# A change to a kernel

A Trainium2 kernel in Tile. Each change is traced through the code before it is run; then its result is given, and at the end why.

## The inputs

From the reference program:

~~~python
kernel_name = 'mk_decoder_preln_d2_seqx_r8_a07fb5'
~~~

The reference program's inputs, by name, type and shape:

~~~text
x: float32 [1, 1024, 128]
ctx_768: float32 [1, 6404, 96]
L0_attn_w_q: float32 [128, 128]
L0_attn_w_k: float32 [128, 128]
L0_attn_w_v: float32 [128, 128]
L0_attn_w_o: float32 [128, 128]
L0_xattn_wq: float32 [128, 128]
L0_xattn_bq: float32 [128]
L0_xattn_wk: float32 [96, 128]
L0_xattn_bk: float32 [128]
L0_xattn_wv: float32 [96, 128]
L0_xattn_bv: float32 [128]
L0_xattn_wo: float32 [128, 128]
L0_xattn_bo: float32 [128]
L0_ffn_rw1: float32 [128, 512]
L0_ffn_rb1: float32 [512]
L0_ffn_rw2: float32 [512, 8]
L0_ffn_rb2: float32 [8]
L0_ffn_W1: float32 [8, 128, 512]
L0_ffn_b1: float32 [8, 512]
L0_ffn_W2: float32 [8, 512, 128]
L0_ffn_b2: float32 [8, 128]
L1_attn_Wq: float32 [128, 128]
L1_attn_bq: float32 [128]
L1_attn_Wdown: float32 [128, 32]
L1_attn_bdown: float32 [32]
L1_attn_Wup: float32 [32, 256]
L1_attn_bup: float32 [256]
L1_attn_Wout: float32 [128, 128]
L1_attn_bout: float32 [128]
L1_xattn_w_q: float32 [128, 1024]
L1_xattn_w_kv: float32 [96, 2048]
L1_xattn_w_out: float32 [1024, 128]
L1_xattn_b_out: float32 [128]
L1_ffn_Wg: float32 [128, 8]
L1_ffn_bg: float32 [8]
L1_ffn_W1: float32 [8, 128, 512]
L1_ffn_W2: float32 [8, 512, 128]
L1_ffn_W3: float32 [8, 128, 512]
~~~

## The kernel

This version passes the check below. Parts that the changes do not touch are left out, as marked.

~~~python
from collections import deque
from contextlib import ExitStack
import numpy as np
import concourse.bass as bass
import concourse.tile as tile
from concourse import mybir
from concourse.masks import make_identity
FP = mybir.dt.float32
FPR = mybir.dt.float32r
BF = mybir.dt.bfloat16
I32 = mybir.dt.int32
AF = mybir.ActivationFunctionType
ALU = mybir.AluOpType
AX = mybir.AxisListType
PSUM = bass.MemoryType.PSUM
DRAM = bass.MemoryType.DRAM
T = 1024
TH = 512
E = 128
H = 16
HP = 8
DH = 8
SK = 6404
NKT = 51
CTX = 96
NE = 8
FF = 512
NC = FF // 128
EPS = 1e-5
D_LO = 1e-26
D_HI = 1e30
VW = 168
NFLAG = 32
ISQ8 = float(1.0 / np.sqrt(np.float32(8.0)))
NEG = -3.0e38
def ktile(j, s):
    return min(128, s - 128 * j)
class Task:
    def __init__(self, gen):
        self.gen, self.done = gen, False
    def step(self):
        if not self.done:
            try:
                next(self.gen)
            except StopIteration:
                self.done = True
    def finish(self):
        while not self.done:
            self.step()
class Decoder:
    def __init__(self, tc, io, out, exact_max, flags=None):
        self.tc, self.nc, self.io, self.out = tc, tc.nc, io, out
        self.exact = exact_max
        self.flags = flags
        self.nflag = 0
        self.pre = "g_" if exact_max else "f_"
        self.tasks = deque()
    def pool(self, ctx, name, bufs=1, **kw):
        if "space" not in kw:
            kw["reuse_waits"] = "tile"
        return ctx.enter_context(self.tc.tile_pool(name=self.pre + name, bufs=bufs, **kw))
    def mm(self, out, lhsT, rhs, start=True, stop=True, **kw):
        self.nc.tensor.matmul(out=out, lhsT=lhsT, rhs=rhs, start=start, stop=stop, **kw)
    def sc(self, name="sc"):
        return self.ps.tile([128, 2, 512], FP, name=name, tag="sc")
    def bank(self, name="acc"):
        return self.pa.tile([128, 512], FP, name=name, tag="acc")
    def wk(self, i, name, dtype=FP):
        return self.wkp.tile([128, TH], dtype, name=name, tag=f"s{i}")
    def spawn(self, gen):
        t = Task(gen)
        self.tasks.append(t)
        return t
    def tick(self, n=1):
        for _ in range(n):
            while self.tasks and self.tasks[0].done:
                self.tasks.popleft()
            if self.tasks:
                self.tasks[0].step()
    def need(self, *tasks):
        for t in tasks:
            t.finish()
    def run(self):
        with ExitStack() as ctx:
            self.setup(ctx)
            with ExitStack() as cr:
                with ExitStack() as cb:
                    self.open_l0(cb)
                    with ExitStack() as cq:
                        self.open_a0(cq)
                        pre = [Task(self.a0_pre(h)) for h in range(2)]
                        kv0 = [Task(self.k0_steps()), Task(self.v0_steps())]
                        pre[0].step()
                        self.init_l0()
                        self.need(pre[0])
                        self.load_ops(self.a0, 0, TH, 0)
                        self.need(pre[1])
                        self.load_ops(self.a0, 0, TH, 4)
                        self.tasks.extend(kv0)
                        self.attend8(0, TH, True, self.a0, tick=1, lag=2,
                                     ahead=lambda: self.load_ops(self.a0, 1, T, 0))
                        self.need(kv0[0])
                        pre = Task(self.chain(self.tail8(0, self.a0), self.x0_pre(0)))
# ... lines 104 to 135 left out
    def chain(self, *gens):
        for g in gens:
            yield from g
    def pause(self, n):
        for _ in range(n):
            yield
    def store(self, h):
        self.nc.sync.dma_start(
            out=self.out.rearrange("o (t p) d -> p (o t) d", p=128)[:, 4 * h:4 * h + 4, :], in_=self.x[h])
    def setup(self, ctx):
# ... lines 146 to 150 left out
        self.wkp = self.pool(ctx, "wk", bufs=1)
# ... lines 152 to 154 left out
        self.xT = [None, None]
        self.xn = [None, None]
        xin = self.io["x"].rearrange("o (t p) d -> p (o t) d", p=128)
        for h in range(2):
            self.x[h] = self.xp.tile([128, 4, E], FP, name="x", tag=f"x{h}")
            (nc.sync if h == 0 else nc.scalar).dma_start(out=self.x[h], in_=xin[:, 4 * h:4 * h + 4, :])
        self.ident = c.tile([128, 128], FP, name="ident")
        make_identity(nc, self.ident)
        self.ones = c.tile([128, 128], FP, name="ones")
        nc.vector.memset(self.ones, 1.0)
        self.onesb = c.tile([128, 128], BF, name="onesb")
        nc.vector.memset(self.onesb, 1.0)
        self.mhalf = c.tile([128, 4], FP, name="mhalf")
        nc.vector.memset(self.mhalf, -0.5)
        self.half = c.tile([128, 1], FP, name="half")
        nc.vector.memset(self.half, 0.5)
        bf = c.tile([128, H, DH], FP, name="blkf")
# ... lines 172 to 176 left out
        self.blk = c.tile([128, 128], BF, name="blk")
        nc.vector.tensor_copy(self.blk, bf.rearrange("p h d -> p (h d)"))
        self.half2 = c.tile([128, 32], BF, name="half2")
# ... lines 180 to 182 left out
    def new_flag(self):
        f = self.flags[:, self.nflag:self.nflag + 1]
        self.nflag += 1
        return f
    def bcast_row(self, pool, ap, n, name):
        t = pool.tile([128, n], FP, name=name)
        self.nc.sync.dma_start(out=t, in_=ap.rearrange("(o d) -> o d", o=1).broadcast_to([128, n]))
        return t
    def load(self, pool, name, shape, eng=None):
        t = pool.tile(shape, FP, name=name)
        (eng or self.nc.sync).dma_start(out=t, in_=self.io[name])
        return t
    def norm_steps(self, h):
        nc = self.nc
        x = self.x[h]
        st = self.lnp.tile([128, 4, 6], FP, name="ln_st", tag=f"st{h}")
        mv = self.lnp.tile([128, 4, 2], FP, name="ln_mv", tag=f"mv{h}")
        ve = self.lnp.tile([128, 4], FP, name="ln_ve", tag=f"ve{h}")
        rs = self.lnp.tile([128, 4], FP, name="ln_rs", tag=f"rs{h}")
        xn = self.lnp.tile([128, 4, E], FP, name="ln_xn", tag=f"xn{h}")
        xT = self.lnp.tile([128, TH], FP, name="ln_xT", tag=f"xT{h}")
        for t in range(4):
            nc.vector.bn_stats(out=st[:, t, :], in_=x[:, t, :])
        for t in range(4):
            nc.vector.bn_aggr(out=mv[:, t, :], in_=st[:, t, :])
        nc.gpsimd.tensor_scalar(ve, mv[:, :, 1], EPS, None, ALU.add)
        nc.gpsimd.tensor_tensor(rs, ve, self.mhalf, ALU.pow)
        yield
        for t in range(4):
            nc.vector.tensor_scalar(xn[:, t, :], x[:, t, :], mv[:, t, 0:1], rs[:, t:t + 1],
                                    ALU.subtract, ALU.mult)
        yield
        tp = self.sc("tp")
        for t in range(4):
            nc.tensor.transpose(tp[:, 0, 128 * t:128 * t + 128], xn[:, t, :], self.ident)
        nc.vector.tensor_copy(xT, tp[:, 0, :])
        self.xn[h], self.xT[h] = xn, xT
        yield
    def split3(self, dst, src, tmp):
        nc = self.nc
        nc.vector.tensor_copy(dst[:, 0, :], src)
        nc.vector.tensor_tensor(tmp, src, dst[:, 0, :], ALU.subtract)
        nc.vector.tensor_copy(dst[:, 1, :], tmp)
        nc.vector.tensor_tensor(dst[:, 2, :], tmp, dst[:, 1, :], ALU.subtract)
    def write_q(self, aug, q4):
        dma = self.nc.sync.dma_start
        dma(out=aug[:, 0:3, :], in_=q4[:, 0:3, :])
        dma(out=aug[:, 3:5, :], in_=q4[:, 0:2, :])
        dma(out=aug[:, 5:7, :], in_=q4[:, 0:4:3, :])
    def write_k(self, aug, k4, eng=None):
        dma = (eng or self.nc.sync).dma_start
        n = k4.shape[-1]
        dma(out=aug[:, 0:3, :], in_=k4[:, 0:1, :].broadcast_to([128, 3, n]))
        dma(out=aug[:, 3:5, :], in_=k4[:, 1:2, :].broadcast_to([128, 2, n]))
        dma(out=aug[:, 5:7, :], in_=k4[:, 2:4, :])
    def head_norms(self, src, n, dst):
        sq = self.wkp.tile([128, TH], BF, name="sq", tag="sq")
        self.nc.gpsimd.tensor_tensor(sq[:, 0:n], src, src, ALU.mult)
        t = self.sc("nm")
        self.mm(t[:, 0, 0:n], self.blk, sq[:, 0:n])
        self.nc.vector.tensor_reduce(dst, t[:, 0, 0:n], AX.X, ALU.max)
        return t[:, 0, 0:n]
    def shift_row(self, q2, qmx, kmx, dst):
        nc = self.nc
        s = [self.wkp.tile([128, 1], FP, name=f"sh{i}") for i in range(5)]
        nc.vector.tensor_scalar(s[0], qmx, 1e-30, None, ALU.max)
        nc.vector.tensor_tensor(s[1], kmx, s[0], ALU.mult)
        nc.vector.reciprocal(s[2], s[0])
        nc.vector.tensor_tensor(s[2], kmx, s[2], ALU.mult)
        nc.gpsimd.tensor_tensor(s[3], s[1], self.half, ALU.pow)
        nc.gpsimd.tensor_tensor(s[4], s[2], self.half, ALU.pow)
        nc.vector.tensor_scalar(s[3], s[3], -0.0625, None, ALU.mult)
        nc.vector.tensor_scalar(s[4], s[4], -0.0625, None, ALU.mult)
        nc.vector.tensor_scalar(dst, q2, s[4], s[3], ALU.mult, ALU.add)
    def q_steps(self, L, h, qT, kmx):
        nc = self.nc
        q4 = self.wkp.tile([128, 4, TH], BF, name="q4", tag="q4")
        tmp = self.wk(6, "tmp")
        self.split3(q4, qT, tmp)
        yield
        if self.exact:
            nc.vector.memset(q4[:, 3, :], 0.0)
        else:
            mq = self.wkp.tile([128, 1], FP, name="mq", tag="mq")
            q2 = self.head_norms(qT, TH, mq)
            yield
            self.shift_row(q2, mq, kmx, q4[:, 3, :])
        self.write_q(L["qa"][h], q4)
        yield
    def open_l0(self, ctx):
        nc, io = self.nc, self.io
        sp = self.pool(ctx, "l0")
        kp = self.pool(ctx, "l0_k")
        t2 = self.pool(ctx, "l0_t2", bufs=2)
        dp = self.pool(ctx, "l0_d", space=DRAM)
        self.ctxT = kp.tile([CTX + 1, SK], FP, name="ctxT")
        n = 4
        w = SK // n
        for i in range(n):
            (nc.gpsimd if i % 2 else nc.sync).dma_start(out=self.ctxT[:, i * w:(i + 1) * w],
                                                        in_=io["ctxT"][:, i * w:(i + 1) * w])
        Kt = [kp.tile([128, SK], BF, name=f"kt{i}") for i in range(2)]
        Qt = [kp.tile([128, 2, TH], BF, name=f"qt{i}") for i in range(2)]
        c = dict(t2=t2, K=Kt, sp=sp, loads=0)
        self.a0 = dict(c, name="a0", ops={}, batch=4)
        self.x0 = dict(c, name="x0", ops={}, batch=1, Q=Qt)
        for L, s in ((self.a0, T), (self.x0, SK)):
            L["ka"] = dp.tile([128, 7, s], BF, name=L["name"] + "_ka")
            L["qa"] = [dp.tile([128, 7, TH], BF, name=f"{L['name']}_qa{h}") for h in range(2)]
            L["od"] = [dp.tile([HP, 4, 32, TH], FP, name=f"{L['name']}_od{h}") for h in range(2)]
        if self.exact:
            self.gp = self.pool(ctx, "l0_g")
            self.gd = self.pool(ctx, "l0_gd", bufs=2, space=DRAM)
        w = self.load(sp, "a0_w", [128, 4, E], nc.scalar)
        self.kvw = self.load(sp, "x0_wkv", [CTX + 1, 2, E], nc.scalar)
        self.a0["w"], self.a0["wo"] = w, w[:, 3, :]
        self.a0["bo"] = None
        x0w = self.load(sp, "x0_w", [128, 2, E])
        self.x0["wq"], self.x0["wo"] = x0w[:, 0, :], x0w[:, 1, :]
        self.x0["bq"] = self.load(sp, "x0_bq", [128, 1])
        self.x0["bo"] = self.bcast_row(sp, io["x0_bo"], E, "x0_bo")
        self.a0["mx"] = [sp.tile([128, 2], FP, name=f"a0_mx{h}") for h in range(2)]
        self.x0["kmax"] = sp.tile([128, 16], FP, name="x0_kmax")
        self.a0["V"] = [sp.tile([128, 4, VW], FP, name=f"va{h}") for h in range(2)]
        self.V0 = sp.tile([128, NKT, VW], FP, name="V0")
    def open_a0(self, ctx):
        qp = self.pool(ctx, "a0_q")
        self.a0["Q"] = [qp.tile([128, 4, 2, TH], BF, name=f"qb{i}") for i in range(2)]
    def init_l0(self):
        nc = self.nc
        for i in range(2):
            nc.vector.memset(self.a0["Q"][i], 0.0)
            for b in (32, 96):
                nc.gpsimd.memset(self.a0["K"][i][b:b + 32, :], 0.0)
        for h in range(2):
            nc.gpsimd.memset(self.a0["V"][h], 1.0)
        for i in range(2):
            nc.gpsimd.memset(self.x0["Q"][i], 0.0)
        nc.gpsimd.memset(self.V0, 1.0)
    def v_view(self, V):
        return V[:, :, 0:144].rearrange("p t (h n) -> p t h n", n=9)[:, :, :, 0:8]
    def a0_pre(self, h):
        nc, L = self.nc, self.a0
        yield from self.norm_steps(h)
        xT, w = self.xT[h], L["w"]
        pj = self.sc("pj")
        for i in (1, 0):
            self.mm(pj[:, i, :], w[:, i, :], xT)
        c4 = L["t2"].tile([128, 2, 4, TH], BF, name="k4", tag="k4")
        r = L["t2"].tile([128, 2, TH], FP, name="kr", tag="kr", bufs=1)
        nc.scalar.copy(c4[:, :, 0, :], pj)
        nc.vector.tensor_tensor(r, pj, c4[:, :, 0, :], ALU.subtract)
        if not self.exact:
            sq = L["t2"].tile([128, 2, TH], BF, name="ksq", tag="ksq", bufs=1)
            nc.scalar.activation(sq, pj, AF.Square)
        yield
        nc.gpsimd.memset(c4[:, 1, 3, :], 1.0)
        nc.vector.tensor_copy(c4[:, :, 1, :], r)
        nc.vector.tensor_tensor(c4[:, :, 2, :], r, c4[:, :, 1, :], ALU.subtract)
        self.write_k(L["ka"][:, :, TH * h:TH * h + TH], c4[:, 1], nc.gpsimd)
        yield
        if self.exact:
            nc.vector.memset(c4[:, 0, 3, :], 0.0)
        else:
            nm = self.sc("nm")
            for i in (1, 0):
                self.mm(nm[:, i, :], self.blk, sq[:, i, :])
            mx = L["mx"][h]
            nc.vector.tensor_reduce(mx, nm, AX.X, ALU.max)
            if h:
                nc.vector.tensor_tensor(mx[:, 1:2], L["mx"][0][:, 1:2], mx[:, 1:2], ALU.max)
            self.shift_row(nm[:, 0, :], mx[:, 0:1], mx[:, 1:2], c4[:, 0, 3, :])
        self.write_q(L["qa"][h], c4[:, 0])
        yield
        pv = self.sc("pv")
        for t in range(4):
            self.mm(pv[:, 0, 128 * t:128 * t + 128], xT[:, 128 * t:128 * t + 128], w[:, 2, :])
        nc.scalar.copy(self.v_view(L["V"][h]), pv[:, 0, :].rearrange("p (t h d) -> p t h d", t=4, d=DH))
        yield
    def k0_steps(self):
        nc, L = self.nc, self.x0
        w = self.kvw
        nch = (SK + T - 1) // T
        for c in range(nch):
            n = min(T, SK - T * c)
            sl = slice(T * c, T * c + n)
            pj = self.sc("pk").rearrange("p a b -> p (a b)")
            for q in range(0, n, 512):
                e = min(n, q + 512)
                self.mm(pj[:, q:e], w[:, 0, :], self.ctxT[:, T * c + q:T * c + e])
            k4 = L["t2"].tile([128, 4, T], BF, name="k4", tag="k4")
            r = L["t2"].tile([128, T], FP, name="kr", tag="kr", bufs=1)
            nc.scalar.copy(k4[:, 0, 0:n], pj[:, 0:n])
            nc.gpsimd.memset(k4[:, 3, 0:n], 1.0)
            yield
            nc.vector.tensor_tensor(r[:, 0:n], pj[:, 0:n], k4[:, 0, 0:n], ALU.subtract)
            if not self.exact:
                sq = L["t2"].tile([128, T], BF, name="ksq", tag="ksq", bufs=1)
                nc.gpsimd.tensor_tensor(sq[:, 0:n], k4[:, 0, 0:n], k4[:, 0, 0:n], ALU.mult)
            yield
            nc.vector.tensor_copy(k4[:, 1, 0:n], r[:, 0:n])
            nc.vector.tensor_tensor(k4[:, 2, 0:n], r[:, 0:n], k4[:, 1, 0:n], ALU.subtract)
            self.write_k(L["ka"][:, :, sl], k4[:, :, 0:n])
            yield
            if not self.exact:
                t = self.sc("nm").rearrange("p a b -> p (a b)")
                for q in range(0, n, 512):
                    e = min(n, q + 512)
                    self.mm(t[:, q:e], self.blk, sq[:, q:e])
                nc.vector.tensor_reduce(L["kmax"][:, c:c + 1], t[:, 0:n], AX.X, ALU.max)
        if not self.exact:
            km = L["sp"].tile([128, 1], FP, name="x0_km")
            nc.vector.tensor_reduce(km, L["kmax"][:, 0:nch], AX.X, ALU.max)
            L["km"] = km
    def v0_steps(self):
        nc, w = self.nc, self.kvw
        vv = self.v_view(self.V0)
        for j0 in range(0, NKT, 4):
            pv = self.sc("pv")
            js = range(j0, min(j0 + 4, NKT))
            for j in js:
                kw = ktile(j, SK)
                self.mm(pv[0:kw, 0, 128 * (j - j0):128 * (j - j0) + 128], self.ctxT[:, 128 * j:128 * j + kw],
                        w[:, 1, :])
            full = sum(ktile(j, SK) == 128 for j in js)
            pr = pv[:, 0, :].rearrange("p (t h d) -> p t h d", t=4, d=DH)
            eng = nc.vector.tensor_copy if (j0 // 4) % 2 else nc.scalar.copy
            if full:
                eng(vv[:, j0:j0 + full], pr[:, 0:full])
            if full < len(js):
                kw = ktile(js[-1], SK)
                eng(vv[0:kw, js[-1]], pr[0:kw, full])
            yield
    def x0_pre(self, h):
        nc, L = self.nc, self.x0
        yield from self.norm_steps(h)
        pj = self.sc("pj")
        self.mm(pj[:, 0, :], L["wq"], self.xT[h])
        qT = self.wk(4, "qT")
        nc.vector.tensor_scalar(qT, pj[:, 0, :], L["bq"], None, ALU.add)
        yield
        yield from self.q_steps(L, h, qT, L.get("km"))
    def load_ops(self, L, h, s, p):
        if (h, p) in L["ops"]:
            return L["ops"][(h, p)]
        dma = self.nc.sync.dma_start
        kr = L["ka"].rearrange("p g n -> (p g) n")
        qr = L["qa"][h].rearrange("p g n -> (p g) n")
        i = L["loads"] % 2
        L["loads"] += 1
        Kt, Qt = L["K"][i], L["Q"][i]
        n = L["batch"]
        for hh in range(2):
            b = slice(64 * hh, 64 * hh + 56)
            if n == 1:
                r = slice(56 * (2 * p + hh), 56 * (2 * p + hh) + 56)
                dma(out=Qt[b, hh, :], in_=qr[r, :])
                dma(out=Kt[b, 0:s], in_=kr[r, 0:s])
            else:
                r = slice(112 * p, 112 * (p + n))
                q4 = qr[r, :].rearrange("(a c r) n -> c r a n", c=2, r=56)[hh]
                k4 = kr[r, 0:s].rearrange("(a c r) n -> c r a n", c=2, r=56)[hh]
                dma(out=Qt[b, :, hh, :], in_=q4)
                dma(out=Kt[b, 0:n * s].rearrange("r (a n) -> r a n", a=n), in_=k4)
        for k in range(n):
            L["ops"][(h, p + k)] = (Kt[:, k * s:(k + 1) * s], Qt if n == 1 else Qt[:, k])
        return L["ops"][(h, p)]
    def attend8(self, h, s, causal, L, tick=1, lag=1, ahead=None):
        nc = self.nc
        nk = (s + 127) // 128
        if L["name"] == "x0":
            Vt = lambda j: (self.V0, j)
        else:
            Vt = lambda j: (L["V"][j // 4], j % 4)
        groups = [(p, [j for j in (j0, j0 + 1) if j < nk]) for p in range(HP) for j0 in range(0, nk, 2)]
        npg = (nk + 1) // 2
        lastj = [max(j for j in range(nk) if j % 2 == r) for r in range(2)]
        accs, P = {}, {}
        def fetch(p):
            if p < HP:
                return self.load_ops(L, h, s, p)
            if ahead is not None:
                ahead()
        def offset(j):
            return max(0, 128 * j - TH * h) if causal else 0
        def scores(i):
# ... lines 469 to 472 left out
            for j in js:
# ... lines 474 to 477 left out
                t = P[(i, j)] = self.pp.tile([128, 2, TH], FP, name="P", tag="P")
# ... lines 479 to 486 left out
        def pv(i):
# ... lines 488 to 491 left out
            for hh in range(2):
                for j in js:
                    kw = ktile(j, s)
                    off = offset(j) if j >= 2 else 0
                    g = 32 * (2 * hh + j % 2)
                    c = 9 * (2 * p + hh)
                    V, jj = Vt(j)
                    self.mm(a[g:g + 32, off:TH], V[0:kw, jj, c:c + 32], P[(i, j)][0:kw, hh, off:TH],
# ... lines 500 to 502 left out
            if i % npg == npg - 1:
                ae = L["t2"].tile([128, TH], FP, name="ae", tag="ae")
# ... lines 505 to 515 left out
    def tail8(self, h, L):
# ... lines 517 to 537 left out
        xn = self.xp.tile([128, 4, E], FP, name="x", tag=f"x{h}")
# ... lines 539 to 543 left out
    def check_den(self, den, lo, hi):
        if self.exact:
            return
        nc = self.nc
        a, b = self.wk(6, "ck_a"), self.wk(7, "ck_b")
        nc.gpsimd.tensor_scalar(a, den, lo, None, ALU.is_ge)
        nc.gpsimd.tensor_scalar(b, den, hi, None, ALU.is_le)
        nc.gpsimd.tensor_tensor(a, a, b, ALU.mult)
        nc.vector.tensor_reduce(self.new_flag(), a, AX.X, ALU.min)
    def max_rows8(self, h, s, causal, Kt, Qt):
        nc = self.nc
        for hh in range(2):
            b = 64 * hh
            m = self.gp.tile([128, 4], FP, name="mx")
            for t in range(4):
                lim = TH * h + 128 * (t + 1) if causal else s
                nch = (lim + 1023) // 1024
                mc = self.gp.tile([128, 8], FP, name="mc")
                for c in range(nch):
                    w = min(1024, lim - 1024 * c)
                    sc = self.sc().rearrange("p a b -> p (a b)")
                    for q in range(0, w, 512):
                        ww = min(512, w - q)
                        self.mm(sc[:, q:q + ww], Qt[b:b + 56, hh, 128 * t:128 * t + 128],
                                Kt[b:b + 56, 1024 * c + q:1024 * c + q + ww])
                    src = sc
                    if causal:
                        src = self.gp.tile([128, 1024], FP, name="msb")
                        nc.scalar.copy(src[:, 0:w], sc[:, 0:w])
                        nc.gpsimd.affine_select(out=src[:, w - 128:w], in_=src[:, w - 128:w], pattern=[[-1, 128]],
                                                compare_op=ALU.is_ge, fill=NEG, base=0, channel_multiplier=1)
                    nc.vector.tensor_reduce(mc[:, c:c + 1], src[:, 0:w], AX.X, ALU.max)
                nc.vector.tensor_reduce(m[:, t:t + 1], mc[:, 0:nch], AX.X, ALU.max)
            self.neg_rows(self.gp, self.gd, m, [Qt[b + 7 * i + 6:b + 7 * i + 7, hh, :] for i in range(3)])
    def neg_rows(self, pool, dpool, m, dst):
        nc = self.nc
        nm = pool.tile([128, 4], FP, name="nm_a")
        tmp = pool.tile([128, 4], FP, name="nm_t")
        s3 = pool.tile([128, 3, 4], BF, name="nm_b")
        f3 = pool.tile([128, 3, 4], FP, name="nm_f")
        nc.vector.tensor_scalar(nm, m, -1.0, None, ALU.mult)
        self.split3(s3, nm, tmp)
        nc.vector.tensor_copy(f3, s3)
        tp = self.sc("nmp")
        nc.tensor.transpose(tp[0:12, 0, 0:128], f3.rearrange("p a b -> p (a b)"), self.ident)
        tb = pool.tile([12, 128], BF, name="nm_o")
        nc.vector.tensor_copy(tb, tp[0:12, 0, 0:128])
        d = dpool.tile([12, 128], BF, name="nm_d")
        nc.sync.dma_start(out=d, in_=tb)
        for i in range(3):
            nc.sync.dma_start(out=dst[i], in_=d[4 * i:4 * i + 4, :].rearrange("(o b) n -> o (b n)", o=1))
    def gates(self, pool, lg, bias, tri):
        nc = self.nc
        sh = [128, 4, NE, NE]
        s3 = [128, 4, NE]
        s = pool.tile(s3, FP, name="g_s")
        nc.vector.tensor_tensor(s, lg, bias.unsqueeze(1).broadcast_to(s3), ALU.add)
        gt = pool.tile(sh, FP, name="g_gt")
        ge = pool.tile(sh, FP, name="g_ge")
# ... lines 603 to 608 left out
        rk = pool.tile(s3, FP, name="g_rk")
        nc.vector.tensor_reduce(rk, gt, AX.X, ALU.add)
        m = pool.tile([128, 4], FP, name="g_m")
        nc.vector.tensor_reduce(m, s, AX.X, ALU.max)
        d = pool.tile(s3, FP, name="g_d")
        nc.vector.tensor_tensor(d, s, m.unsqueeze(2).broadcast_to(s3), ALU.subtract)
        ex = pool.tile(s3, FP, name="g_e")
        nc.scalar.activation(ex, d, AF.Exp)
        nc.vector.scalar_tensor_tensor(ex, rk, 1.5, ex, ALU.is_lt, ALU.mult)
        dn = pool.tile([128, 4], FP, name="g_dn")
        nc.vector.tensor_reduce(dn, ex, AX.X, ALU.add)
        rd = pool.tile([128, 4], FP, name="g_rd")
        nc.vector.reciprocal(rd, dn)
        g = pool.tile(s3, FP, name="gate")
        nc.vector.tensor_tensor(g, ex, rd.unsqueeze(2).broadcast_to(s3), ALU.mult)
        return g
    def tri_mask(self, pool):
        nc = self.nc
        t = pool.tile([128, NE, NE], FP, name="tri")
        nc.gpsimd.memset(t, 1.0)
        nc.gpsimd.affine_select(out=t, in_=t, pattern=[[1, NE], [-1, NE]], compare_op=ALU.is_gt, fill=0.0,
                                base=0, channel_multiplier=0)
        return t
    def gate_T(self, pool, g):
        gp = self.sc("gT")
        for t in range(4):
            self.nc.tensor.transpose(gp[0:NE, 0, 128 * t:128 * t + 128], g[:, t, :], self.ident)
        gT = pool.tile([NE, TH], FP, name="gateT")
        self.nc.vector.tensor_copy(gT, gp[0:NE, 0, :])
        return gT
    def open_ffn0(self, ctx):
        io = self.io
        kw = dict(side="right")
        wp = self.pool(ctx, "f0_w", **kw)
        F = self.f0 = dict(we=self.pool(ctx, "f0_we", bufs=3, **kw), e={})
# ... lines 644 to 651 left out
    def open_ffn0_rest(self, ctx):
        F = self.f0
        F["hp"] = self.pool(ctx, "f0_h", bufs=2, side="right")
        F["tp"] = self.pool(ctx, "f0_t", side="right")
    def expert0(self, hf, e):
        F = self.f0
        if e >= NE:
            hf, e = hf + 1, e - NE
        if hf < 2 and (hf, e) not in F["e"]:
            t = F["e"][(hf, e)] = F["we"].tile([128, 2, FF], FP, name="we", tag="we")
            self.nc.sync.dma_start(out=t[:, 0, :], in_=self.io["f0_W1"][e])
            self.nc.sync.dma_start(out=t[:, 1, :].rearrange("p (c d) -> p c d", d=E),
                                   in_=self.io["f0_W2"][e].rearrange("(c p) d -> p c d", p=128))
        return F["e"].get((hf, e))
    def ffn0(self, hf, rate):
        nc, F = self.nc, self.f0
        xT, bb, tp = self.xT[hf], F["bb"], F["tp"]
        def hidden(w, bcol):
            h = F["hp"].tile([128, NC, TH], FP, name="h", tag="h")
            for c in range(0, NC, 2):
                pj = self.sc("h")
                for i in range(2):
                    self.mm(pj[:, i, :], w[:, 128 * (c + i):128 * (c + i) + 128], xT)
                for i in range(2):
                    b = bb[:, bcol + c + i:bcol + c + i + 1]
                    nc.scalar.activation(h[:, c + i, :], pj[:, i, :], AF.Relu, bias=b)
                self.tick(rate)
            return h
# ... lines 680 to 686 left out
        xn = self.xp.tile([128, 4, E], FP, name="x", tag=f"x{hf}")
        ys = {}
        def expert(e):
            h = hs.pop(e)
            y = self.bank("y").rearrange("p (t d) -> p t d", d=E)
            w2 = self.expert0(hf, e)[:, 1, :].rearrange("p (c d) -> p c d", d=E)
            for t in range(4):
                for c in range(NC):
                    self.mm(y[:, t, :], h[:, c, 128 * t:128 * t + 128], w2[:, c, :],
                            start=c == 0, stop=c == NC - 1)
            ys[e] = y
        def add(e):
            y = ys.pop(e)
            for t in range(4):
                nc.vector.scalar_tensor_tensor(xn[:, t, :], y[:, t, :], g[:, t, e:e + 1], xn[:, t, :],
                                               ALU.mult, ALU.add)
# ... lines 703 to 719 left out
    def open_attn1(self, ctx):
        io = self.io
        wp = self.pool(ctx, "a1_w")
        A = self.a1 = dict(wp=wp)
        A["tp"] = self.pool(ctx, "a1_t", bufs=1)
        A["bp"] = self.pool(ctx, "a1_b", bufs=1)
        A["lp"] = self.pool(ctx, "a1_l")
        for nme, shp in (("a1_wq", [128, 256]), ("a1_bq", [1, 256]), ("a1_wd", [128, 32]), ("a1_wu", [33, 384]),
                         ("a1_bd", [32, 1]), ("a1_rope", [128, 8, 2, DH]), ("a1_wo", [128, E])):
            A[nme] = self.load(wp, nme, shp)
        A["bo"] = self.bcast_row(wp, io["a1_bo"], E, "a1_bo")
    def attn1(self, hf):
# ... lines 732 to 734 left out
        xT = self.xT[hf]
        base = A["lp"].tile([128, 4, E], FP, name="xb")
        nc.gpsimd.tensor_tensor(base, self.x[hf], A["bo"].unsqueeze(1).broadcast_to([128, 4, E]), ALU.add)
        lat = A["lp"].tile([33, TH], FP, name="lat")
        nc.gpsimd.memset(lat[32:33, :], 1.0)
        pj = self.sc("pj")
        self.mm(pj[0:32, 0, :], A["a1_wd"], xT)
        nc.vector.tensor_scalar(lat[0:32, :], pj[0:32, 0, :], A["a1_bd"], None, ALU.add)
        xn = self.xp.tile([128, 4, E], FP, name="x", tag=f"x{hf}")
# ... lines 744 to 746 left out
        for t in range(4):
# ... lines 748 to 752 left out
            rt = tp.tile([128, 2, 2, E], FP, name="rt")
# ... lines 754 to 758 left out
            v = tp.tile([128, E], FP, name="v")
            nc.scalar.copy(v, pj[:, 1, 256:384])
            qk = tp.tile([128, 2, H, DH], FP, name="qk")
            nc.vector.tensor_tensor(qk.rearrange("p i h d -> p i (h d)"), rt[:, :, 0, :], rt[:, :, 1, :], ALU.add)
            yield
            s = tp.tile([128, H, H], FP, name="s")
            for i in range(2):
                hs = slice(8 * i, 8 * i + 8)
                pr = bp.tile(hg, FP, name="pr", tag="pr")
# ... lines 768 to 771 left out
            m = tp.tile([128, H], FP, name="m")
            nc.vector.tensor_reduce(m, s, AX.X, ALU.max)
            nc.vector.tensor_tensor(s, s, m.unsqueeze(2).broadcast_to([128, H, H]), ALU.subtract)
            e = tp.tile([128, H, H], FP, name="e")
            nc.scalar.activation(e, s, AF.Exp, scale=ISQ8)
            yield
            dn = tp.tile([128, H], FP, name="dn")
            nc.vector.tensor_reduce(dn, e, AX.X, ALU.add)
            rd = tp.tile([128, H], FP, name="rd")
            nc.vector.reciprocal(rd, dn)
            yield
            o = tp.tile([128, H, DH], FP, name="o")
            for i in range(2):
                hs = slice(8 * i, 8 * i + 8)
                pv = bp.tile(hd, FP, name="pv", tag="pv")
# ... lines 787 to 795 left out
            oT = tp.tile([128, 128], FP, name="oT")
# ... lines 797 to 803 left out
    def open_x1(self, ctx):
        X = self.x1 = {}
        kw = dict(side="right")
# ... lines 807 to 816 left out
    def xattn1(self, ctx, ca, other):
        nc, io, X = self.nc, self.io, self.x1
        sp, kp, vp, wp, cp, sm = (X[k] for k in ("sp", "kp", "vp", "wp", "cp", "sm"))
        NCH = (SK + 511) // 512
        den = [sp.tile([128, 2, TH], FP, name=f"den{i}") for i in range(2)]
        W, C, K, V, Q, bias, sqs, nk, acc, P, qn = {}, {}, {}, {}, {}, {}, {}, {}, {}, {}, {}
        xacc = [None, None]
        def base(hf):
            xacc[hf] = self.xp.tile([128, 4, E], FP, name="x", tag=f"x{hf}")
            nc.gpsimd.tensor_tensor(xacc[hf], self.x[hf], X["bo"].unsqueeze(1).broadcast_to([128, 4, E]), ALU.add)
        def weights(p):
            t = W[p] = wp.tile([128, 4, 128], FP, name="w", tag="w")
            nc.sync.dma_start(out=t, in_=io["x1_w"][p])
            if not self.exact:
                nk[p] = sm.tile([128, 4], FP, name="nk", tag="nk")
                nc.vector.memset(nk[p], 0.0)
        def ctx_chunk(p, c, tag):
            c %= NCH
            w = min(512, SK - 512 * c)
            t = C[(c, tag)] = cp.tile([CTX, 512], FP, name="cc", tag=tag)
            nc.sync.dma_start(out=t[:, 0:w], in_=io["ctxT"][0:CTX, 512 * c:512 * c + w])
        def key_chunk(p, c):
# ... lines 839 to 844 left out
            kt = K[(p, c)] = kp.tile([128, 2, 512], FPR, name="kt", tag="kt")
# ... lines 846 to 852 left out
            sq = sm.tile([128, 512], BF, name="sq", tag=f"sq{c % 4}", bufs=1)
# ... lines 854 to 862 left out
        def value_chunk(p, c):
# ... lines 864 to 867 left out
            vt = V[(p, c)] = vp.tile([128, 4, 128], FP, name="vt", tag="vt")
# ... lines 869 to 877 left out
        def query(p, hh, hf):
# ... lines 879 to 882 left out
            hi = qp.tile([128, TH], FPR, name="qhi", tag=f"hi{hh}{hf}")
            lo = qp.tile([128, TH], FPR, name="qlo", tag=f"lo{hh}{hf}")
# ... lines 885 to 889 left out
            if hh == 0:
                qn[(p, hf)] = sm.tile([128, TH], BF, name="qsq", tag=f"qsq{hf}", bufs=1)
            a = slice(64 * hh, 64 * hh + 64)
            nc.scalar.activation(qn[(p, hf)][a, :], pq[a, :], AF.Square)
        def bound(p, hfs):
            b = sm.tile([128, 2], FP, name="bias", tag=f"bias{hfs[0]}")
# ... lines 896 to 904 left out
            n2 = sm.tile([128, 2], FP, name="n2", tag="n2")
# ... lines 906 to 911 left out
            mx = sm.tile([1, 2, 32], FP, name="mx", tag="mx")
            nc.vector.tensor_reduce(mx, tp.rearrange("o a (g r) -> o a r g", g=4), AX.X, ALU.max)
            pr = sm.tile([1, 2], FP, name="pr", tag="pr")
# ... lines 915 to 920 left out
        def max_pass(p, hf):
            for hh in range(2):
                t3 = sh[(hh, hf)] = sm.tile([3, TH], BF, name="shr", tag=f"shr{hh}{hf}", bufs=1)
                hi, lo = Q[(p, hh, hf)]
                m = sm.tile([128, 4], FP, name="xm", tag="xm")
                for t in range(4):
                    mc = sm.tile([128, 16], FP, name="xmc", tag="xmc")
# ... lines 928 to 936 left out
        def scores(p, j, hfs):
# ... lines 938 to 942 left out
            for hh in range(2):
# ... lines 944 to 950 left out
                t = P[(p, j, hfs, hh)] = self.pp.tile([128, 2, TH], FP, name="P", tag="P")
                s = slice(hfs[0], hfs[-1] + 1)
                nc.scalar.activation(t[0:kw, s], sc[0:kw, s], AF.Exp, scale=0.125,
                                     bias=bias[(p, hfs[0])][0:kw, hh:hh + 1])
        def pv(p, j, hfs):
            c, i = j // 4, j % 4
            kw = ktile(j, SK)
# ... lines 958 to 997 left out
        for hh in range(2):
# ... lines 999 to 1041 left out
    def open_ffn1(self, ctx):
        nc, io = self.nc, self.io
        wp = self.pool(ctx, "f1_w")
        F = self.f1 = dict(we=self.pool(ctx, "f1_we", bufs=2), e={})
# ... lines 1046 to 1048 left out
        oneh = F["oneh"] = wp.tile([NE, NE, 128], FP, name="oneh")
# ... lines 1050 to 1052 left out
        zb = F["zb"] = wp.tile([1, 512], BF, name="zb")
# ... lines 1054 to 1056 left out
    def open_ffn1_rest(self, ctx):
        F = self.f1
        kw = dict(side="right")
        F["hp"] = self.pool(ctx, "f1_h", bufs=2, **kw)
        F["tp"] = self.pool(ctx, "f1_t", bufs=2, **kw)
    def expert1(self, hf, e):
        F = self.f1
        if e >= NE:
            hf, e = hf + 1, e - NE
        if hf < 2 and (hf, e) not in F["e"]:
            t = F["e"][(hf, e)] = F["we"].tile([128, 3, FF], FP, name="we", tag="we")
            self.nc.sync.dma_start(out=t[:, 0, :], in_=self.io["f1_W1"][e])
            self.nc.sync.dma_start(out=t[:, 1, :], in_=self.io["f1_W3"][e])
            self.nc.sync.dma_start(out=t[:, 2, :].rearrange("p (c d) -> p c d", d=E),
                                   in_=self.io["f1_W2"][e].rearrange("(c p) d -> p c d", p=128))
        return F["e"].get((hf, e))
    def ffn1(self, hf):
        nc, F = self.nc, self.f1
        xT, xtok, tp = self.xT[hf], self.xn[hf], F["tp"]
        base = tp.tile([128, 4, E], FP, name="xb")
# ... lines 1077 to 1085 left out
        def hidden(e):
# ... lines 1087 to 1089 left out
            xs = tp.tile([128, TH], FP, name="xs", tag="xs")
            nc.vector.tensor_tensor(xs, xT, wb, ALU.mult)
            h = F["hp"].tile([128, NC, TH], FP, name="h", tag="h")
            for c in range(NC):
# ... lines 1094 to 1096 left out
                sg = tp.tile([128, TH], FP, name="sg", tag="sg")
# ... lines 1098 to 1111 left out
        xn = self.xp.tile([128, 4, E], FP, name="x", tag=f"x{hf}")
# ... lines 1113 to 1159 left out
def rope_tables():
    inv = np.float32(1.0) / np.float32(10000.0) ** (np.arange(0, DH, 2, dtype=np.float32) / np.float32(DH))
    fr = (np.arange(T, dtype=np.float32)[:, None] * inv[None]).astype(np.float32)
    co, si = np.cos(fr), np.sin(fr)
    one = np.concatenate([co, co, -si, si], axis=1).reshape(8, 128, 2, DH).transpose(1, 0, 2, 3)
    return np.ascontiguousarray(one.astype(np.float32))
def decoder_kernel(tc, io, out):
    nc = tc.nc
    with ExitStack() as ctx:
        fp = ctx.enter_context(tc.tile_pool(name="flags", bufs=1))
        flags = fp.tile([128, NFLAG], FP, name="flags")
        nc.vector.memset(flags, 1.0)
        Decoder(tc, io, out, False, flags).run()
        with tc.tile_pool(name="flag_ps", bufs=1, space=PSUM) as pp:
            mn = fp.tile([128, 1], FP, name="mn")
            nc.vector.tensor_reduce(mn, flags, AX.X, ALU.min)
            bad = fp.tile([128, 1], FP, name="bad")
            nc.vector.tensor_scalar(bad, mn, -1.0, 1.0, ALU.mult, ALU.add)
            one = fp.tile([128, 1], FP, name="one")
            nc.vector.memset(one, 1.0)
            t = pp.tile([1, 1], FP, name="t")
            nc.tensor.matmul(out=t, lhsT=bad, rhs=one, start=True, stop=True)
            cnt = fp.tile([1, 1], I32, name="cnt")
# ... lines 1183 to 1186 left out
def kernel(**inputs):
# ... lines 1188 to 1191 left out
    io = {n: nc.dram_tensor(f"in_{n}", a.shape, mybir.dt.from_np(a.dtype), kind="ExternalInput").ap()
          for n, a in arrays.items()}
    arrays = {f"in_{n}": a for n, a in arrays.items()}
    out = nc.dram_tensor("out_0", (1, T, E), FP, kind="ExternalOutput").ap()
# ... lines 1196 to 1200 left out
~~~

## The check

Each version is built for the chip and then run in the instruction-level simulator with its race detector on. The run must end, and the outputs must be finite and agree with the reference within bounds. A version can fail by a data race, a semaphore race, a deadlock, NaN or inf, wrong values, a read of memory that it has not written, or a refusal by the build. The simulator fills memory that was never written with NaN and refuses most reads of bytes that still belong to an earlier tile. Tile gives a tile its slot at its first write; tiles of one tag take their slots in the order in which the code first writes them, while other ready work may be reordered; a deadlock over slots is found when the kernel is built.

## Change 1, to the kernel above

~~~diff
--- before.py
+++ after.py
@@ -29,7 +29,7 @@
 EPS = 1e-5
 D_LO = 1e-26
 D_HI = 1e30
-VW = 168
+VW = 9 * H
 NFLAG = 32
 ISQ8 = float(1.0 / np.sqrt(np.float32(8.0)))
 NEG = -3.0e38
@@ -94,6 +94,8 @@
                         self.init_l0()
                         self.need(pre[0])
                         self.load_ops(self.a0, 0, TH, 0)
+                        for _ in range(8):
+                            kv0[0].step()
                         self.need(pre[1])
                         self.load_ops(self.a0, 0, TH, 4)
                         self.tasks.extend(kv0)
@@ -220,21 +222,20 @@
         yield
     def split3(self, dst, src, tmp):
         nc = self.nc
-        nc.vector.tensor_copy(dst[:, 0, :], src)
-        nc.vector.tensor_tensor(tmp, src, dst[:, 0, :], ALU.subtract)
-        nc.vector.tensor_copy(dst[:, 1, :], tmp)
-        nc.vector.tensor_tensor(dst[:, 2, :], tmp, dst[:, 1, :], ALU.subtract)
-    def write_q(self, aug, q4):
+        nc.vector.tensor_copy(dst[0], src)
+        nc.vector.tensor_tensor(tmp, src, dst[0], ALU.subtract)
+        nc.vector.tensor_copy(dst[1], tmp)
+        nc.vector.tensor_tensor(dst[2], tmp, dst[1], ALU.subtract)
+    def write_q(self, aug, q6):
         dma = self.nc.sync.dma_start
-        dma(out=aug[:, 0:3, :], in_=q4[:, 0:3, :])
-        dma(out=aug[:, 3:5, :], in_=q4[:, 0:2, :])
-        dma(out=aug[:, 5:7, :], in_=q4[:, 0:4:3, :])
+        dma(out=aug[:, 0:6, :], in_=q6)
+        dma(out=aug[:, 6:8, :], in_=q6[:, 0:2, :])
     def write_k(self, aug, k4, eng=None):
         dma = (eng or self.nc.sync).dma_start
         n = k4.shape[-1]
         dma(out=aug[:, 0:3, :], in_=k4[:, 0:1, :].broadcast_to([128, 3, n]))
-        dma(out=aug[:, 3:5, :], in_=k4[:, 1:2, :].broadcast_to([128, 2, n]))
-        dma(out=aug[:, 5:7, :], in_=k4[:, 2:4, :])
+        dma(out=aug[:, 3:6, :], in_=k4[:, 1:4, :])
+        dma(out=aug[:, 6:8, :], in_=k4[:, 3:4, :].broadcast_to([128, 2, n]))
     def head_norms(self, src, n, dst):
         sq = self.wkp.tile([128, TH], BF, name="sq", tag="sq")
         self.nc.gpsimd.tensor_tensor(sq[:, 0:n], src, src, ALU.mult)
@@ -256,18 +257,20 @@
         nc.vector.tensor_scalar(dst, q2, s[4], s[3], ALU.mult, ALU.add)
     def q_steps(self, L, h, qT, kmx):
         nc = self.nc
-        q4 = self.wkp.tile([128, 4, TH], BF, name="q4", tag="q4")
+        q6 = self.wkp.tile([128, 6, TH], BF, name="q6", tag="q6")
         tmp = self.wk(6, "tmp")
-        self.split3(q4, qT, tmp)
+        self.split3([q6[:, i, :] for i in range(3)], qT, tmp)
+        nc.gpsimd.tensor_copy(q6[:, 3, :], q6[:, 0, :])
+        nc.gpsimd.memset(q6[:, 5, :], 0.0)
         yield
         if self.exact:
-            nc.vector.memset(q4[:, 3, :], 0.0)
+            nc.vector.memset(q6[:, 4, :], 0.0)
         else:
             mq = self.wkp.tile([128, 1], FP, name="mq", tag="mq")
             q2 = self.head_norms(qT, TH, mq)
             yield
-            self.shift_row(q2, mq, kmx, q4[:, 3, :])
-        self.write_q(L["qa"][h], q4)
+            self.shift_row(q2, mq, kmx, q6[:, 4, :])
+        self.write_q(L["qa"][h], q6)
         yield
     def open_l0(self, ctx):
         nc, io = self.nc, self.io
@@ -287,8 +290,8 @@
         self.a0 = dict(c, name="a0", ops={}, batch=4)
         self.x0 = dict(c, name="x0", ops={}, batch=1, Q=Qt)
         for L, s in ((self.a0, T), (self.x0, SK)):
-            L["ka"] = dp.tile([128, 7, s], BF, name=L["name"] + "_ka")
-            L["qa"] = [dp.tile([128, 7, TH], BF, name=f"{L['name']}_qa{h}") for h in range(2)]
+            L["ka"] = dp.tile([128, 8, s], BF, name=L["name"] + "_ka")
+            L["qa"] = [dp.tile([128, 8, TH], BF, name=f"{L['name']}_qa{h}") for h in range(2)]
             L["od"] = [dp.tile([HP, 4, 32, TH], FP, name=f"{L['name']}_od{h}") for h in range(2)]
         if self.exact:
             self.gp = self.pool(ctx, "l0_g")
@@ -303,61 +306,66 @@
         self.x0["bo"] = self.bcast_row(sp, io["x0_bo"], E, "x0_bo")
         self.a0["mx"] = [sp.tile([128, 2], FP, name=f"a0_mx{h}") for h in range(2)]
         self.x0["kmax"] = sp.tile([128, 16], FP, name="x0_kmax")
-        self.a0["V"] = [sp.tile([128, 4, VW], FP, name=f"va{h}") for h in range(2)]
-        self.V0 = sp.tile([128, NKT, VW], FP, name="V0")
+        self.a0["V"] = [sp.tile([128, 4 * VW + 24], FP, name=f"va{h}") for h in range(2)]
+        self.V0 = sp.tile([128, NKT * VW + 24], FP, name="V0")
     def open_a0(self, ctx):
         qp = self.pool(ctx, "a0_q")
         self.a0["Q"] = [qp.tile([128, 4, 2, TH], BF, name=f"qb{i}") for i in range(2)]
     def init_l0(self):
         nc = self.nc
-        for i in range(2):
-            nc.vector.memset(self.a0["Q"][i], 0.0)
-            for b in (32, 96):
-                nc.gpsimd.memset(self.a0["K"][i][b:b + 32, :], 0.0)
-        for h in range(2):
-            nc.gpsimd.memset(self.a0["V"][h], 1.0)
-        for i in range(2):
-            nc.gpsimd.memset(self.x0["Q"][i], 0.0)
-        nc.gpsimd.memset(self.V0, 1.0)
+        for n, Q in ((0, self.a0["Q"][0]), (1, self.a0["Q"][1]), (2, self.x0["Q"][0]), (3, self.x0["Q"][1])):
+            Q = Q if n < 2 else Q.unsqueeze(1)
+            eng = nc.vector if n < 2 else nc.gpsimd
+            eng.memset(Q[64:128, :, 0, :], 0.0)
+            eng.memset(Q[0:64, :, 1, :], 0.0)
+        for V in (*self.a0["V"], self.V0):
+            n = V.shape[-1] - 24
+            nc.gpsimd.memset(V[:, n - VW:n + 24], 0.0)
+            nc.gpsimd.memset(self.v_view(V)[:, :, :, DH:DH + 1], 1.0)
     def v_view(self, V):
-        return V[:, :, 0:144].rearrange("p t (h n) -> p t h n", n=9)[:, :, :, 0:8]
+        n = V.shape[-1] - 24
+        return V[:, 0:n].rearrange("p (t h n) -> p t h n", h=H, n=DH + 1)
     def a0_pre(self, h):
         nc, L = self.nc, self.a0
         yield from self.norm_steps(h)
         xT, w = self.xT[h], L["w"]
         pj = self.sc("pj")
-        for i in (1, 0):
-            self.mm(pj[:, i, :], w[:, i, :], xT)
-        c4 = L["t2"].tile([128, 2, 4, TH], BF, name="k4", tag="k4")
+        for i in range(2):
+            self.mm(pj[:, i, :], w[:, 1 - i, :], xT)
+        c10 = L["t2"].tile([128, 10, TH], BF, name="k4", tag="k4")
         r = L["t2"].tile([128, 2, TH], FP, name="kr", tag="kr", bufs=1)
-        nc.scalar.copy(c4[:, :, 0, :], pj)
-        nc.vector.tensor_tensor(r, pj, c4[:, :, 0, :], ALU.subtract)
+        k, q = c10[:, 0:4, :], c10[:, 4:10, :]
+        p1, p2, p3 = c10[:, 0:5:4, :], c10[:, 3:6:2, :], c10[:, 1:7:5, :]
+        nc.scalar.copy(p1, pj)
+        nc.vector.tensor_tensor(r, pj, p1, ALU.subtract)
         if not self.exact:
             sq = L["t2"].tile([128, 2, TH], BF, name="ksq", tag="ksq", bufs=1)
             nc.scalar.activation(sq, pj, AF.Square)
         yield
-        nc.gpsimd.memset(c4[:, 1, 3, :], 1.0)
-        nc.vector.tensor_copy(c4[:, :, 1, :], r)
-        nc.vector.tensor_tensor(c4[:, :, 2, :], r, c4[:, :, 1, :], ALU.subtract)
-        self.write_k(L["ka"][:, :, TH * h:TH * h + TH], c4[:, 1], nc.gpsimd)
+        nc.gpsimd.memset(k[:, 2, :], 1.0)
+        nc.gpsimd.memset(q[:, 5, :], 0.0)
+        nc.scalar.copy(q[:, 3, :], pj[:, 1, :])
+        nc.vector.tensor_copy(p2, r)
+        nc.vector.tensor_tensor(p3, r, p2, ALU.subtract)
+        self.write_k(L["ka"][:, :, TH * h:TH * h + TH], k, nc.gpsimd)
         yield
         if self.exact:
-            nc.vector.memset(c4[:, 0, 3, :], 0.0)
+            nc.vector.memset(q[:, 4, :], 0.0)
         else:
             nm = self.sc("nm")
-            for i in (1, 0):
+            for i in range(2):
                 self.mm(nm[:, i, :], self.blk, sq[:, i, :])
             mx = L["mx"][h]
             nc.vector.tensor_reduce(mx, nm, AX.X, ALU.max)
             if h:
-                nc.vector.tensor_tensor(mx[:, 1:2], L["mx"][0][:, 1:2], mx[:, 1:2], ALU.max)
-            self.shift_row(nm[:, 0, :], mx[:, 0:1], mx[:, 1:2], c4[:, 0, 3, :])
-        self.write_q(L["qa"][h], c4[:, 0])
+                nc.vector.tensor_tensor(mx[:, 0:1], L["mx"][0][:, 0:1], mx[:, 0:1], ALU.max)
+            self.shift_row(nm[:, 1, :], mx[:, 1:2], mx[:, 0:1], q[:, 4, :])
+        self.write_q(L["qa"][h], q)
         yield
         pv = self.sc("pv")
         for t in range(4):
             self.mm(pv[:, 0, 128 * t:128 * t + 128], xT[:, 128 * t:128 * t + 128], w[:, 2, :])
-        nc.scalar.copy(self.v_view(L["V"][h]), pv[:, 0, :].rearrange("p (t h d) -> p t h d", t=4, d=DH))
+        nc.scalar.copy(self.v_view(L["V"][h])[:, :, :, 0:DH], pv[:, 0, :].rearrange("p (t h d) -> p t h d", t=4, d=DH))
         yield
     def k0_steps(self):
         nc, L = self.nc, self.x0
@@ -373,15 +381,15 @@
             k4 = L["t2"].tile([128, 4, T], BF, name="k4", tag="k4")
             r = L["t2"].tile([128, T], FP, name="kr", tag="kr", bufs=1)
             nc.scalar.copy(k4[:, 0, 0:n], pj[:, 0:n])
-            nc.gpsimd.memset(k4[:, 3, 0:n], 1.0)
+            nc.gpsimd.memset(k4[:, 2, 0:n], 1.0)
             yield
             nc.vector.tensor_tensor(r[:, 0:n], pj[:, 0:n], k4[:, 0, 0:n], ALU.subtract)
             if not self.exact:
                 sq = L["t2"].tile([128, T], BF, name="ksq", tag="ksq", bufs=1)
                 nc.gpsimd.tensor_tensor(sq[:, 0:n], k4[:, 0, 0:n], k4[:, 0, 0:n], ALU.mult)
             yield
-            nc.vector.tensor_copy(k4[:, 1, 0:n], r[:, 0:n])
-            nc.vector.tensor_tensor(k4[:, 2, 0:n], r[:, 0:n], k4[:, 1, 0:n], ALU.subtract)
+            nc.vector.tensor_copy(k4[:, 3, 0:n], r[:, 0:n])
+            nc.vector.tensor_tensor(k4[:, 1, 0:n], r[:, 0:n], k4[:, 3, 0:n], ALU.subtract)
             self.write_k(L["ka"][:, :, sl], k4[:, :, 0:n])
             yield
             if not self.exact:
@@ -390,13 +398,14 @@
                     e = min(n, q + 512)
                     self.mm(t[:, q:e], self.blk, sq[:, q:e])
                 nc.vector.tensor_reduce(L["kmax"][:, c:c + 1], t[:, 0:n], AX.X, ALU.max)
+            yield
         if not self.exact:
             km = L["sp"].tile([128, 1], FP, name="x0_km")
             nc.vector.tensor_reduce(km, L["kmax"][:, 0:nch], AX.X, ALU.max)
             L["km"] = km
     def v0_steps(self):
         nc, w = self.nc, self.kvw
-        vv = self.v_view(self.V0)
+        vv = self.v_view(self.V0)[:, :, :, 0:DH]
         for j0 in range(0, NKT, 4):
             pv = self.sc("pv")
             js = range(j0, min(j0 + 4, NKT))
@@ -433,17 +442,18 @@
         Kt, Qt = L["K"][i], L["Q"][i]
         n = L["batch"]
         for hh in range(2):
-            b = slice(64 * hh, 64 * hh + 56)
+            b = slice(64 * hh, 64 * hh + 64)
             if n == 1:
-                r = slice(56 * (2 * p + hh), 56 * (2 * p + hh) + 56)
+                r = slice(64 * (2 * p + hh), 64 * (2 * p + hh) + 64)
                 dma(out=Qt[b, hh, :], in_=qr[r, :])
-                dma(out=Kt[b, 0:s], in_=kr[r, 0:s])
             else:
-                r = slice(112 * p, 112 * (p + n))
-                q4 = qr[r, :].rearrange("(a c r) n -> c r a n", c=2, r=56)[hh]
-                k4 = kr[r, 0:s].rearrange("(a c r) n -> c r a n", c=2, r=56)[hh]
+                q4 = qr[128 * p:128 * (p + n), :].rearrange("(a c r) n -> c r a n", c=2, r=64)[hh]
                 dma(out=Qt[b, :, hh, :], in_=q4)
-                dma(out=Kt[b, 0:n * s].rearrange("r (a n) -> r a n", a=n), in_=k4)
+        if n == 1:
+            dma(out=Kt[:, 0:s], in_=kr[128 * p:128 * p + 128, 0:s])
+        else:
+            dma(out=Kt[:, 0:n * s].rearrange("r (a n) -> r a n", a=n),
+                in_=kr[128 * p:128 * (p + n), 0:s].rearrange("(a r) n -> r a n", r=128))
         for k in range(n):
             L["ops"][(h, p + k)] = (Kt[:, k * s:(k + 1) * s], Qt if n == 1 else Qt[:, k])
         return L["ops"][(h, p)]
@@ -451,9 +461,9 @@
         nc = self.nc
         nk = (s + 127) // 128
         if L["name"] == "x0":
-            Vt = lambda j: (self.V0, j)
+            Vt = lambda j: (self.V0, VW * j)
         else:
-            Vt = lambda j: (L["V"][j // 4], j % 4)
+            Vt = lambda j: (L["V"][j // 4], VW * (j % 4))
         groups = [(p, [j for j in (j0, j0 + 1) if j < nk]) for p in range(HP) for j0 in range(0, nk, 2)]
         npg = (nk + 1) // 2
         lastj = [max(j for j in range(nk) if j % 2 == r) for r in range(2)]
@@ -495,8 +505,8 @@
                     off = offset(j) if j >= 2 else 0
                     g = 32 * (2 * hh + j % 2)
                     c = 9 * (2 * p + hh)
-                    V, jj = Vt(j)
-                    self.mm(a[g:g + 32, off:TH], V[0:kw, jj, c:c + 32], P[(i, j)][0:kw, hh, off:TH],
+                    V, o = Vt(j)
+                    self.mm(a[g:g + 32, off:TH], V[0:kw, o + c:o + c + 32], P[(i, j)][0:kw, hh, off:TH],
                             start=j < 2, stop=j == lastj[j % 2])
             for j in js:
                 del P[(i, j)]
@@ -564,8 +574,8 @@
                     sc = self.sc().rearrange("p a b -> p (a b)")
                     for q in range(0, w, 512):
                         ww = min(512, w - q)
-                        self.mm(sc[:, q:q + ww], Qt[b:b + 56, hh, 128 * t:128 * t + 128],
-                                Kt[b:b + 56, 1024 * c + q:1024 * c + q + ww])
+                        self.mm(sc[:, q:q + ww], Qt[b:b + 64, hh, 128 * t:128 * t + 128],
+                                Kt[b:b + 64, 1024 * c + q:1024 * c + q + ww])
                     src = sc
                     if causal:
                         src = self.gp.tile([128, 1024], FP, name="msb")
@@ -574,7 +584,7 @@
                                                 compare_op=ALU.is_ge, fill=NEG, base=0, channel_multiplier=1)
                     nc.vector.tensor_reduce(mc[:, c:c + 1], src[:, 0:w], AX.X, ALU.max)
                 nc.vector.tensor_reduce(m[:, t:t + 1], mc[:, 0:nch], AX.X, ALU.max)
-            self.neg_rows(self.gp, self.gd, m, [Qt[b + 7 * i + 6:b + 7 * i + 7, hh, :] for i in range(3)])
+            self.neg_rows(self.gp, self.gd, m, [Qt[b + 8 * i + 4:b + 8 * i + 5, hh, :] for i in range(3)])
     def neg_rows(self, pool, dpool, m, dst):
         nc = self.nc
         nm = pool.tile([128, 4], FP, name="nm_a")
@@ -582,7 +592,7 @@
         s3 = pool.tile([128, 3, 4], BF, name="nm_b")
         f3 = pool.tile([128, 3, 4], FP, name="nm_f")
         nc.vector.tensor_scalar(nm, m, -1.0, None, ALU.mult)
-        self.split3(s3, nm, tmp)
+        self.split3([s3[:, i, :] for i in range(3)], nm, tmp)
         nc.vector.tensor_copy(f3, s3)
         tp = self.sc("nmp")
         nc.tensor.transpose(tp[0:12, 0, 0:128], f3.rearrange("p a b -> p (a b)"), self.ident)
~~~

### Trace

1. Diff in order.
 - `VW` 168 → 144.
 - `run`: eight `kv0[0].step()` calls before `pre[1]`.
 - `split3` takes an indexable list; `write_q` and `write_k` write 8 rows per feature.
 - `q_steps`: tile `q6`, [128,6,512] BF.
 - `open_l0`: DRAM `ka`/`qa` get 8 rows; `V`/`V0` become flat with 24 pad columns.
 - `init_l0`: half-tile Q memsets, no K memset, partial V memsets; `v_view` is now 9 wide.
 - `a0_pre`: `c10` under tag `k4`, K and Q swapped in `pj`, `nm`, `mx`.
 - `k0_steps`: planes permuted, one more `yield`; `v0_steps` slices the view.
 - `load_ops`: 64-row heads, one K DMA; `attend8` uses flat V offsets; `max_rows8` uses 64 rows and offset 8i+4; `neg_rows` passes a list.

2. Row pairing. q rows 0..5 are `q6` = q1,q2,q3,q1,shift,0; rows 6,7 are q1,q2. `k4` holds k1,k3,1,k2. K rows 0..2 are k1, rows 3..5 are `k4[:, 1:4, :]` = k3,1,k2, rows 6,7 are k2,k2. Products: q1k1, q2k1, q3k1, q1k3, shift·1, 0·k2, q1k2, q2k2. The old seven rows give the same seven terms. The zero row multiplies a finite k2.

3. `c10` planes. k is planes 0..3 and q is planes 4..9. `0:5:4` gives 0,4 (k1,q1). `3:6:2` gives 3,5 (k plane 3 = k2, q plane 1 = q2). `1:7:5` gives 1,6 (k plane 1 = k3, q plane 2 = q3). Plane 2 is memset to 1, plane 7 copied from `pj[:, 1, :]`, plane 8 is the shift or 0, plane 9 is 0. All ten are written before their DMAs. `pj[:, 0]` uses `w[:, 1]` (K) and `pj[:, 1]` uses `w[:, 0]` (Q), matching p1's order.

4. Does the swapped `mx` reach the right argument? `sq` follows `pj`, so mx column 0 is K and column 1 is Q. For h=1 the running maximum is on column 0. `shift_row(nm[:, 1, :], mx[:, 1:2], mx[:, 0:1], ...)` passes q2, qmx, kmx. Consistent.

5. `q_steps`: planes 0..2 from `split3`, plane 3 a GpSimd SBUF copy of plane 0, plane 4 memset or shift, plane 5 zero. The new GpSimd operands are all in SBUF; the Trainium skill forbids that engine only PSUM. The new read of `pj` is on ScalarE, which may read PSUM.

6. Head rows. `(p g)` gives row 8p+g, so head h owns 64h..64h+63, and pair p owns 128p..128p+127. K for p=0, n=4, s=512: `kr[0:512, 0:512]` as r a n is [128,4,512], matching `Kt[:, 0:2048]` split by a=4. For h=1, s=1024 it fills 4096 of 6404 columns. For x0, p=7 reads rows 896..1023, the last ones. In bounds.

7. Are Q's zeros still enough? Slot 0 gets rows 0..63 by DMA and 64..127 by memset; slot 1 the reverse. Both halves meet, so no Q byte is unwritten. K's old pad rows 56..63 and 120..127 are now data from the full 128-row DMA. The `scores` matmul is left out; a full 128-row contraction reads defined bytes and zeros out the other head. The x0 `Q.unsqueeze(1)` is [128,1,2,512], so the same 4-D slices apply.

8. V spill. For p=7, hh=1: c=135, and `o + c + 32` ends at o+167, 23 columns past the 144-column tile. For j=0 it reads tile 1's columns 0..22. For j=3 in a0 it ends at 432+167=599, inside 600. For x0 j=50: 7200+167=7367, inside 7368. The last tile has kw=4, so v0 writes only rows 0..3; j=49 spills over all 128 rows. The memset of `V[:, n - VW:n + 24]` covers 7200..7367 on every row, then ones land in column 8. So rows 4..127 are defined.

9. Could the spill read a later tile before v0 writes it? Spilling needs c above 112, that is head 13 on, so p≥6. By then p=0 must already have used every tile's own values. The finish of `kv0[1]` is in left-out lines. The wanted rows, 0..8 of each group, come from the head's own 9 columns. How `tail8` picks rows is left out.

10. Ones: `v_view(V)[:, :, :, DH:DH+1]` writes all 51×16 (or 4×16) denominator columns. Value copies target `0:DH`, so they never overwrite them.

11. Eight early steps. Chunk 0: step 1 pk, step 2 r and sq, step 3 write_k, step 4 nm and the new yield. Steps 5..8 repeat it for chunk 1. Tag `ksq` (bufs=1) is read by nm in steps 4 and 8, before `pre[1]` writes its own. `kr` is last read in step 7. Tag `k4` (bufs=2) goes in order pre0, chunk 0, chunk 1, pre1, each predecessor's readers already issued. No wait cycle. `pj` in `pre[0]` is also last read before these steps. Total 28 yields minus 8 leaves 20 plus the tail, close to the old 21 plus tail, and `need(kv0[0])` still precedes `x0_pre`, so `km` exists.

12. Do the DRAM round trips stay ordered? `ka` and `qa` are pool tiles, so write-to-load edges are tracked. The same holds for the K slots shared by a0 and x0.

13. Exact branch: the ones row is g=4 and `b + 8 * i + 4` targets g=4 of features 0..2. The K rows there are ones. The 64-row slices start at 0 and 64. `split3` with `s3[:, i, :]` writes the same planes.

14. Space, per partition: V0 −4800 B, the two `va` −576 B, `k4` +2·2048 B, `q6` +2048 B; net +768 B in layer 0. Outside layer 0 `wk` is +2048 B. The total cannot be formed, since pools are left out.

15. Weighing: no printed line gives a fault. The riskiest new access is tile 49's spill into rows 4..127 of tile 50, closed by `nc.gpsimd.memset(V[:, n - VW:n + 24], 0.0)`. What remains is the 2 KiB growth of `wk` and the unseen `scores` operands. The forecast is a pass.

Verdict before the run: it passes the check (chance of passing: 84 in 100).

### Result

The version passed the check.

## Why change 1 passed

A near version deadlocked:

~~~text
DeadlockException: Deadlock detected!
Tile ksq_326 (needed by I-327, InstActivation from kernel.py::343) is waiting for a slot of tag 'ksq' (without tag= or offset=, a tile's tag is its name) of pool 'f_l0_t2' (bufs=1); all of that tag's slots are held by ksq_291.
If the tiles on a line above must be live at the same time, raise bufs= for their tag or give some of them another tag.
  line 1205, in kernel: with tile.TileContext(nc) as tc:
~~~

From that version to this one:

~~~diff
--- before.py
+++ after.py
@@ -321,6 +321,6 @@
         for V in (*self.a0["V"], self.V0):
             n = V.shape[-1] - 24
+            nc.gpsimd.memset(V[:, n - VW:n + 24], 0.0)
             nc.gpsimd.memset(self.v_view(V)[:, :, :, DH:DH + 1], 1.0)
-            nc.gpsimd.memset(V[:, n:n + 24], 0.0)
     def v_view(self, V):
         n = V.shape[-1] - 24
@@ -399,4 +399,5 @@
                     self.mm(t[:, q:e], self.blk, sq[:, q:e])
                 nc.vector.tensor_reduce(L["kmax"][:, c:c + 1], t[:, 0:n], AX.X, ALU.max)
+            yield
         if not self.exact:
             km = L["sp"].tile([128, 1], FP, name="x0_km")
~~~

The easiest place to break is tag `ksq`, `bufs=1`, shared by `a0_pre` and `k0_steps`. The eight early `kv0[0].step()` calls run between `pre[0]` and `pre[1]`, so the point where the eighth stops matters.

With the added `yield` after the `tensor_reduce` into `L["kmax"]`, a chunk takes four steps: projection, `r` and `sq`, `write_k`, then the `nm` matmuls. Step 8 ends chunk 1, after `self.mm(t[:, q:e], self.blk, sq[:, q:e])`. Every `ksq` reader is therefore written before `pre[1]` writes its own with `nc.scalar.activation(sq, pj, AF.Square)`.

Without it a chunk has three yields: step 4 does chunk 0's `nm` and chunk 1's projection, step 7 does chunk 1's `nm` and chunk 2's projection, and step 8 writes chunk 2's `sq`. Its readers would come two steps later, in code written after `pre[1]`. The message shows the `InstActivation` for `ksq_326` waiting on `ksq_291`, likely chunk 2's tile; the full cycle is not printed.

The old kernel took no early steps, so `pre[1]` wrote its `ksq` tile before `k0_steps` wrote any. The other hunk between the two versions, the `V` memset, touches no `ksq` tile.

On a chip. No chip run of this version is shown, and a pass in the simulator leaves that open.

The trace in hindsight. The forecast was right. Step 11 decided it: it ran the eight steps by hand, placed the `ksq` readers at steps 4 and 8, and the last `kr` read at step 7. Seven chunks of four yields do give 28, and the space sum does net +768 B. The pass settles the `wk` growth that step 14 could not total, and the unseen `scores` operands of step 7 as far as the simulator goes. Steps 7 and 9 leaned on left-out lines of `scores`, `tail8` and `run`. Step 15 named the V memset as the riskiest access, with the yield count treated only in step 11.

To carry over. When a generator is stepped a fixed number of times ahead of other code that shares its `bufs=1` tags, count its yields and check that the last early step does not stop between a tile's write and its last reader.
